# Deeper ring for the dense one-hot buffers with an earlier build lead, and relocation of the table_halves staging buffer in SBUF

A Trainium2 kernel in raw Bass, reviewed for correctness before it was run.

## The reference

~~~python
import numpy as np
import jax
import jax.numpy as jnp
def _softmax(x, axis=-1):
    return jax.nn.softmax(x, axis=axis)
def _gelu(x):
    return jax.nn.gelu(x, approximate=True)
def _silu(x):
    return jax.nn.silu(x)
def _sigmoid(x):
    return jax.nn.sigmoid(x)
def _layernorm(x, axis=-1, eps=1e-05):
    m = jnp.mean(x, axis=axis, keepdims=True)
    v = jnp.var(x, axis=axis, keepdims=True)
    return (x - m) / jnp.sqrt(v + eps)
def _scatter_add(tgt, idx, src, axis=0):
    return tgt.at[idx].add(src)
def _segment_sum(src, seg, n):
    return jax.ops.segment_sum(src, seg, n)
kernel_name = 'mk_gnn_resnorm_d2_gnn_r8_24da74'
def setup_inputs(seed: int=0):
    np.random.seed(seed)
    _w = jnp.asarray
    def _rec_inputs():
        import jax
        import jax.numpy as jnp
        _gk = jax.random.key(seed)
        x = -0.000202 + 1 * jax.random.normal(jax.random.fold_in(_gk, 1), (6250, 128), jnp.float32)
        _s = jax.random.randint(jax.random.fold_in(_gk, 2), (100000,), 0, 6250, jnp.int32)
        _d = jax.random.randint(jax.random.fold_in(_gk, 3), (100000,), 0, 6250, jnp.int32)
        _loop = jnp.arange(6250, dtype=jnp.int32)
        src = jnp.concatenate([_s, _d, _loop])
        dst = jnp.concatenate([_d, _s, _loop])
        _o = jnp.argsort(dst, stable=True)
        src = src[_o]
        dst = dst[_o]
        edge_type_5 = jax.random.randint(jax.random.fold_in(_gk, 12), (206250,), 0, 5, jnp.int32)
        node_type_3 = jax.random.randint(jax.random.fold_in(_gk, 13), (6250,), 0, 3, jnp.int32)
        return (x, src, dst, edge_type_5, node_type_3)
    x, src, dst, edge_type_5, node_type_3 = _rec_inputs()
    def _L0_gnn_setup():
        import jax, jax.numpy as jnp
        import numpy as np
        N_NODES = 6250
        N_EDGES = 75000
        HIDDEN = 128
        def _sage_conv(x, src, dst, Wl, bl, Wr):
            msg_sum = jax.ops.segment_sum(x[src], dst, num_segments=N_NODES)
            deg = jax.ops.segment_sum(jnp.ones((src.shape[0],), x.dtype), dst, num_segments=N_NODES)
            agg = msg_sum / jnp.maximum(deg, 1.0)[:, None]
            return agg @ Wl.T + bl + x @ Wr.T
        key = jax.random.key(seed)
        ks = jax.random.split(key, 8)
        x = jax.random.normal(ks[0], (N_NODES, HIDDEN), dtype=jnp.float32)
        edge_index = jax.random.randint(ks[1], (2, N_EDGES), 0, N_NODES, dtype=jnp.int32)
        s = 1.0 / np.sqrt(HIDDEN)
        W1l = jax.random.uniform(ks[2], (HIDDEN, HIDDEN), jnp.float32, -s, s)
        b1l = jax.random.uniform(ks[3], (HIDDEN,), jnp.float32, -s, s)
        W1r = jax.random.uniform(ks[4], (HIDDEN, HIDDEN), jnp.float32, -s, s)
        W2l = jax.random.uniform(ks[5], (HIDDEN, HIDDEN), jnp.float32, -s, s)
        b2l = jax.random.uniform(ks[6], (HIDDEN,), jnp.float32, -s, s)
        W2r = jax.random.uniform(ks[7], (HIDDEN, HIDDEN), jnp.float32, -s, s)
        return {'x': x, 'edge_index': edge_index, 'W1l': W1l, 'b1l': b1l, 'W1r': W1r, 'W2l': W2l, 'b2l': b2l, 'W2r': W2r}
    _L0_gnn_all = _L0_gnn_setup()
    _L0_gnn_in = {k: v for k, v in _L0_gnn_all.items() if k in ('W1l', 'b1l', 'W1r', 'W2l', 'b2l', 'W2r')}
    del _L0_gnn_all
    def _L1_gnn_setup():
        import jax, jax.numpy as jnp
        import numpy as np
        N = 6250
        E = 125000
        R = 5
        IN = 128
        TD = 128
        H = 128
        OUT = 128
        NT = 3
        D0 = IN + TD
        def rgcn_conv(x, src, dst, etype, W, root, bias):
            n = x.shape[0]
            seg = dst * R + etype
            x_src = x[src]
            agg = jax.ops.segment_sum(x_src, seg, num_segments=n * R)
            cnt = jax.ops.segment_sum(jnp.ones((src.shape[0],), x.dtype), seg, num_segments=n * R)
            agg = jnp.where(cnt[:, None] > 0, agg / jnp.maximum(cnt, 1.0)[:, None], 0.0)
            agg = agg.reshape(n, R, -1)
            return jnp.einsum('nrd,rdk->nk', agg, W) + x @ root + bias
        key = jax.random.key(seed)
        ks = jax.random.split(key, 16)
        s = 0.05
        return {'x': jax.random.normal(ks[0], (N, IN), jnp.float32), 'node_type': jax.random.randint(ks[1], (N,), 0, NT), 'edge_index': jax.random.randint(ks[2], (2, E), 0, N), 'edge_type': jax.random.randint(ks[3], (E,), 0, R), 'node_emb': jax.random.normal(ks[4], (NT, TD), jnp.float32) * s, 'W1': jax.random.normal(ks[5], (R, D0, D0), jnp.float32) * s, 'root1': jax.random.normal(ks[6], (D0, D0), jnp.float32) * s, 'b1': jnp.zeros((D0,), jnp.float32), 'W2': jax.random.normal(ks[7], (R, D0, H), jnp.float32) * s, 'root2': jax.random.normal(ks[8], (D0, H), jnp.float32) * s, 'b2': jnp.zeros((H,), jnp.float32), 'W3': jax.random.normal(ks[9], (R, H, OUT), jnp.float32) * s, 'root3': jax.random.normal(ks[10], (H, OUT), jnp.float32) * s, 'b3': jnp.zeros((OUT,), jnp.float32)}
    _L1_gnn_all = _L1_gnn_setup()
    _L1_gnn_in = {k: v for k, v in _L1_gnn_all.items() if k in ('node_emb', 'W1', 'root1', 'b1', 'W2', 'root2', 'b2', 'W3', 'root3', 'b3')}
    del _L1_gnn_all
    return {'x': x, 'src': src, 'dst': dst, 'edge_type_5': edge_type_5, 'node_type_3': node_type_3, 'L0_gnn_W1l': _L0_gnn_in['W1l'], 'L0_gnn_b1l': _L0_gnn_in['b1l'], 'L0_gnn_W1r': _L0_gnn_in['W1r'], 'L0_gnn_W2l': _L0_gnn_in['W2l'], 'L0_gnn_b2l': _L0_gnn_in['b2l'], 'L0_gnn_W2r': _L0_gnn_in['W2r'], 'L1_gnn_node_emb': _L1_gnn_in['node_emb'], 'L1_gnn_W1': _L1_gnn_in['W1'], 'L1_gnn_root1': _L1_gnn_in['root1'], 'L1_gnn_b1': _L1_gnn_in['b1'], 'L1_gnn_W2': _L1_gnn_in['W2'], 'L1_gnn_root2': _L1_gnn_in['root2'], 'L1_gnn_b2': _L1_gnn_in['b2'], 'L1_gnn_W3': _L1_gnn_in['W3'], 'L1_gnn_root3': _L1_gnn_in['root3'], 'L1_gnn_b3': _L1_gnn_in['b3']}
def reference(x, src, dst, edge_type_5, node_type_3, L0_gnn_W1l, L0_gnn_b1l, L0_gnn_W1r, L0_gnn_W2l, L0_gnn_b2l, L0_gnn_W2r, L1_gnn_node_emb, L1_gnn_W1, L1_gnn_root1, L1_gnn_b1, L1_gnn_W2, L1_gnn_root2, L1_gnn_b2, L1_gnn_W3, L1_gnn_root3, L1_gnn_b3):
    import jax
    import jax.numpy as jnp
    def _L0_gnn_ref(x, edge_index, W1l, b1l, W1r, W2l, b2l, W2r):
        import jax, jax.numpy as jnp
        import numpy as np
        N_NODES = 6250
        N_EDGES = 75000
        HIDDEN = 128
        def _sage_conv(x, src, dst, Wl, bl, Wr):
            msg_sum = jax.ops.segment_sum(x[src], dst, num_segments=N_NODES)
            deg = jax.ops.segment_sum(jnp.ones((src.shape[0],), x.dtype), dst, num_segments=N_NODES)
            agg = msg_sum / jnp.maximum(deg, 1.0)[:, None]
            return agg @ Wl.T + bl + x @ Wr.T
        src, dst = (edge_index[0], edge_index[1])
        h = jax.nn.relu(_sage_conv(x, src, dst, W1l, b1l, W1r))
        out = _sage_conv(h, src, dst, W2l, b2l, W2r)
        return out
    def _L1_gnn_ref(x, node_type, edge_index, edge_type, node_emb, W1, root1, b1, W2, root2, b2, W3, root3, b3):
        import jax, jax.numpy as jnp
        import numpy as np
        N = 6250
        E = 125000
        R = 5
        IN = 128
        TD = 128
        H = 128
        OUT = 128
        NT = 3
        D0 = IN + TD
        def rgcn_conv(x, src, dst, etype, W, root, bias):
            n = x.shape[0]
            seg = dst * R + etype
            x_src = x[src]
            agg = jax.ops.segment_sum(x_src, seg, num_segments=n * R)
            cnt = jax.ops.segment_sum(jnp.ones((src.shape[0],), x.dtype), seg, num_segments=n * R)
            agg = jnp.where(cnt[:, None] > 0, agg / jnp.maximum(cnt, 1.0)[:, None], 0.0)
            agg = agg.reshape(n, R, -1)
            return jnp.einsum('nrd,rdk->nk', agg, W) + x @ root + bias
        src, dst = (edge_index[0], edge_index[1])
        h = jnp.concatenate([x, node_emb[node_type]], axis=-1)
        h = jax.nn.relu(rgcn_conv(h, src, dst, edge_type, W1, root1, b1))
        h = jax.nn.relu(rgcn_conv(h, src, dst, edge_type, W2, root2, b2))
        h = rgcn_conv(h, src, dst, edge_type, W3, root3, b3)
        return jax.nn.relu(h)
    edge_index = jnp.stack([src, dst])
    x = _layernorm(x + _L0_gnn_ref(x, edge_index, L0_gnn_W1l, L0_gnn_b1l, L0_gnn_W1r, L0_gnn_W2l, L0_gnn_b2l, L0_gnn_W2r), axis=-1)
    x = _layernorm(x + _L1_gnn_ref(x, node_type_3, edge_index, edge_type_5, L1_gnn_node_emb, L1_gnn_W1, L1_gnn_root1, L1_gnn_b1, L1_gnn_W2, L1_gnn_root2, L1_gnn_b2, L1_gnn_W3, L1_gnn_root3, L1_gnn_b3), axis=-1)
    return x
_drawn_inputs = setup_inputs
def setup_inputs(seed=0):
    import zlib
    import numpy as np
    out = dict(_drawn_inputs(seed))
    spreads = {'L1_gnn_b1': (0.0, 0.1), 'L1_gnn_b2': (0.0, 0.1), 'L1_gnn_b3': (0.0, 0.1)}
    factors = {}
    for name, (base, spread) in spreads.items():
        noise = np.random.default_rng([zlib.crc32(name.encode()), seed]).standard_normal(out[name].shape)
        drawn = base * np.exp(spread * noise) if base else spread * noise
        out[name] = jnp.asarray(drawn.astype(out[name].dtype))
    for name, factor in factors.items():
        out[name] = (out[name] * factor).astype(out[name].dtype)
    return out
~~~

## The kernel before

This version passed the check below.

Parts that the change does not touch are left out, as marked.

~~~python
from contextlib import ExitStack
import concourse.bass as bass
from concourse import mybir
P = 128
N_NODES = 6250
N_EDGES = 206250
FEAT = 128
WIDE = 256
RELATIONS = 5
NODE_TYPES = 3
EPS = 1e-5
NODE_TILES = -(-N_NODES // P)
NODES_PADDED = NODE_TILES * P
LAST_NODES = N_NODES - (NODE_TILES - 1) * P
EDGE_TILES = -(-N_EDGES // P)
EDGE_BLOCKS = -(-EDGE_TILES // P)
FULL_BLOCKS = EDGE_TILES // P
LAST_ROWS = N_EDGES // P - FULL_BLOCKS * P
LAST_EDGES = N_EDGES % P
TILES_PADDED = EDGE_BLOCKS * P
PAIRS = NODES_PADDED // 2
REAL_PAIRS = N_NODES // 2
PAIR_BLOCKS = -(-PAIRS // P)
PAIRS_PADDED = PAIR_BLOCKS * P
SPAN_BLOCKS = 5
SPANS = PAIR_BLOCKS // SPAN_BLOCKS
SPAN = SPAN_BLOCKS * P
assert SPANS * SPAN_BLOCKS == PAIR_BLOCKS and REAL_PAIRS * 2 == N_NODES
PIECES = 3
PLANES = NODE_TILES + 1
REAL_COLS = 2 * NODE_TILES
PAIR_COLS = 2 * PLANES
REL_COLS = 2 * NODE_TILES * RELATIONS
EXACT = 16
CHUNK_TILES = 3
CHUNK = CHUNK_TILES * P
CHUNKS = -(-NODE_TILES // CHUNK_TILES)
UNIT = 8
BATCH = 4
COUNT_UNITS = 3
CONVS = 3
GROUP = 4
GROUPS = EDGE_TILES // GROUP
assert GROUP * GROUPS == EDGE_TILES
SPREAD = 24
GROUP_COLS = SPREAD * RELATIONS
WINDOW_TILES = 2
WINDOW = WINDOW_TILES * P
RING = 2 * WINDOW
MESSAGES = 3
ROW = PIECES * FEAT
TYPE_WORDS = 4
TYPED_ROW = TYPE_WORDS + ROW
HALVES = 2
DENSE_ROW = HALVES * FEAT
MARGIN = 4
EDGES_A_NODE = N_EDGES / N_NODES
CHUNKS_DENSE = 7
DENSE_CHUNKS = (0, 7, 7)
DENSE_TILES = 4
DENSE_COLS = DENSE_TILES * P
DENSE_FIRST = NODE_TILES - CHUNKS_DENSE * DENSE_TILES
DENSE_PAIRS = CHUNKS_DENSE * DENSE_COLS // 2
FIRST_DENSE_PAIR = DENSE_FIRST * P // 2
FIRST_DENSE_SPAN = FIRST_DENSE_PAIR // SPAN
SPAN_PAIRS = [slice(max(FIRST_DENSE_PAIR, s * SPAN) - FIRST_DENSE_PAIR, min(PAIRS, (s + 1) * SPAN) - FIRST_DENSE_PAIR) for s in range(SPANS)]
STAGE_NODES = 32
STAGE_PAIRS = STAGE_NODES // 2
STAGES = CHUNKS_DENSE * DENSE_COLS // STAGE_NODES
CHUNK_STAGES = DENSE_COLS // STAGE_NODES
REL_BATCHES = DENSE_PAIRS // BATCH
COUPLES = DENSE_PAIRS // 2
STAGE_COUPLES = STAGE_PAIRS // 2
EMB_ROWS = (RELATIONS + 1) * NODE_TYPES
SLICE_TILES = (13, 12, 12, 12)
SLICES = len(SLICE_TILES)
SLICE_FIRST = [sum(SLICE_TILES[:n]) for n in range(SLICES)]
SLICE_RING = 3
PIECE_TILES = 7
PIECE_BLOCKS = NODE_TILES // PIECE_TILES
PIECE_RING = PIECE_BLOCKS
TASK_STEPS = NODE_TILES * HALVES
LOT_TILES = 2
LOT_RING = 3
LOTS = [(n, at, min(at + LOT_TILES, SLICE_TILES[n])) for n in range(SLICES) for at in range(0, SLICE_TILES[n], LOT_TILES)]
TASK_LOTS = len(LOTS)
LOT_OF_TILE = [l for l, (n, first, end) in enumerate(LOTS) for _ in range(first, end)]
LAST_LOTS = [max(l for l in range(TASK_LOTS) if LOTS[l][0] == n) for n in range(SLICES)]
# ... lines 89 to 147 left out
PLANS = [Plan(v) for v in range(CONVS)]
GROUPS_BEFORE = [sum(p.groups for p in PLANS[:v]) for v in range(CONVS + 1)]
WINDOWS_BEFORE = [sum(p.windows for p in PLANS[:v]) for v in range(CONVS + 1)]
TASKS_BEFORE = [sum(len(p.tasks) for p in PLANS[:v]) for v in range(CONVS + 1)]
BLOCKS_BEFORE = [0, 0, RELATIONS * PIECE_BLOCKS, (RELATIONS + 1) * PIECE_BLOCKS]
def chunk_tiles(c):
    return min(CHUNK_TILES, NODE_TILES - c * CHUNK_TILES)
def resnorm_gnn(nc, a, out):
    f32, f32r, i32, bf16, f16, f8 = mybir.dt.float32, mybir.dt.float32r, mybir.dt.int32, mybir.dt.bfloat16, mybir.dt.float16, mybir.dt.float8e4
    ALU, ACT, AX = mybir.AluOpType, mybir.ActivationFunctionType, mybir.AxisListType
    ds = bass.ds
    dram = lambda name, shape, dt=f32: nc.dram_tensor(name, shape, dt).ap()
# ... lines 160 to 178 left out
    GATHERED = [table_1, table_2.rearrange("n (r f) -> (n r) f", r=RELATIONS), table_3]
    ROWS = [TYPED_ROW, ROW, ROW]
    ctx = ExitStack()
    with ctx:
        sem = lambda name: ctx.enter_context(nc.semaphore(name))
        low_banks = [ctx.enter_context(nc.psum_tensor(f"bank{n}", [P, 512], f32)) for n in range(2)]
        couple_banks = [ctx.enter_context(nc.psum_tensor(f"couple_bank{n}", [P, 2, 512], f32)) for n in range(2)]
        high_banks = [ctx.enter_context(nc.psum_tensor(f"bank{n}", [P, 512], f32)) for n in range(6, 8)]
        bank = low_banks + [pair[:, n, :] for pair in couple_banks for n in range(2)] + high_banks
        SIZE = {f32: 4, f32r: 4, i32: 4, bf16: 2, f16: 2, f8: 1}
        FIRST, END = 16512, 229344
# ... lines 190 to 201 left out
        CONST = 0
# ... lines 203 to 210 left out
        X_BYTES = NODE_TILES * PIECES * P * 2
        A_BYTES = PLANES * CHUNK * 2
# ... lines 213 to 216 left out
        CODES = X2 + X_BYTES
        (lo_code, q_code, rd_code), HOT = lay(CODES, ("lo_code", [P, PAIRS, 2], f16), ("q_code", [P, PAIRS, 2], f16), ("rd_code", [P, PAIRS], f16))
        (lo_hot, q_hot, rd_hot), FIN = lay(HOT, ("lo_hot", [P, 2, UNIT, P], bf16), ("q_hot", [P, 2, UNIT, PAIR_COLS], bf16), ("rd_hot", [P, 2, UNIT, 2 * RELATIONS], bf16))
        FIN = max(FIN, HOT + 7680)
# ... lines 221 to 243 left out
        REL_CODE = passed_end + PAIR_BLOCKS * P * 4 - 2 * DENSE_PAIRS * 4
        (rel_code, lo_plain), rel_code_end = lay(REL_CODE, ("rel_code", [P, DENSE_PAIRS], f32), ("lo_plain", [P, DENSE_PAIRS], f32))
        REL_CODE_CHUNK = (REL_CODE - X2) // (PIECES * P * 2) // CHUNK_TILES
        assert REL_CODE >= X2 + CHUNK_TILES * PIECES * P * 2 and rel_code_end <= passed_end + PAIR_BLOCKS * P * 4
        assert slots_end <= CODES
        X_ROWS = X2 + X_BYTES - NODE_TILES * P * 4
# ... lines 250 to 257 left out
        EMB_AT = 32
# ... lines 259 to 262 left out
        (count_of,), count_of_end = lay(weights_end, ("count_of", [P, RELATIONS, NODE_TILES], f32))
        (x1_T, typed_rows), codes_end = lay(CODES, ("x1_T", [P, NODES_PADDED], f32), ("typed_rows", [P, 2, CHUNK_TILES, TYPED_ROW], bf16))
        (w1_low, w1_root_low, count_all), low_end = lay(
            HOT, ("w1_low", [P, RELATIONS, WIDE], f32), ("w1_root_low", [P, WIDE], f32), ("count_all", [P, NODE_TILES * RELATIONS], f32))
        assert count_of_end <= A0 and codes_end <= HOT and low_end <= FIN
        (table_rows,), _ = lay(HOT, ("table_rows", [P, 2, RELATIONS * ROW], bf16))
        RING_COLS = (RING + SPREAD) * RELATIONS
        (inverse, h_wide), _ = lay(FIN, ("inverse", [P, 2, WINDOW * RELATIONS], f32), ("h_wide", [P, 2, CHUNK], f32))
        (scaled, rest_w, messages, group_hot, root_part, ring), ring_end = lay(
            A0, ("scaled", [P, RELATIONS, WINDOW], f32), ("rest_w", [P, RELATIONS * FEAT], f32),
            ("messages", [P, MESSAGES, GROUP, TYPED_ROW], bf16), ("group_hot", [P, MESSAGES, GROUP, GROUP_COLS], bf16), ("root_part", [P, NODES_PADDED], f32), ("ring", [P, 2, RING_COLS], f32))
        sums, type_sums = ring[:, 0, :], ring[0:NODE_TYPES, 1, :]
        all_end = ring_end - RING_COLS * 4
        (type_scaled, types_in, node_hot), types_end = lay(
            ring_end, ("type_scaled", [EMB_AT + EMB_ROWS, RELATIONS, WINDOW], f32),
            ("types_in", [NODE_TYPES, 2, WINDOW], i32), ("node_hot", [NODE_TYPES, WINDOW], f32))
        (lo_dense_hot, rel_hot, stage), stage_end = lay(
            types_end, ("lo_dense_hot", [P, 2, BATCH, P], bf16), ("rel_hot", [P, 2, BATCH, REL_COLS], bf16),
            ("stage", [P, 2, RELATIONS * NODE_TILES, STAGE_NODES], f8))
        (table_halves, first_x1), first_x1_end = lay(stage_end, ("table_halves", [P, 2, RELATIONS * DENSE_ROW], f32r), ("first_x1", [P, 2, WINDOW], f32))
        (lo_dense, rel_dense), rel_dense_end = lay(CODES, ("lo_dense", [P, DENSE_PAIRS], f32), ("rel_dense", [P, DENSE_PAIRS], f32))
        (iota_rel_i,), iota_rel_end = lay(types_end + 2048, ("iota_rel_i", [P, REL_COLS], i32))
        assert first_x1_end <= CODES and rel_dense_end <= CODES + NODES_PADDED * 4
        PIECE_BYTES, LOT_BYTES = PIECE_TILES * DENSE_ROW * 4, LOT_TILES * DENSE_COLS * 4
        piece_homes = [all_end + n * PIECE_BYTES for n in range(2)]
        lot_homes = [0, 0, all_end + 2 * PIECE_BYTES]
        assert lot_homes[2] + LOT_BYTES <= types_end
        (slices,), slices_end = lay(types_end, ("slices", [P, SLICE_RING, SLICE_TILES[0] * DENSE_COLS], f8))
        assert slices_end <= stage_end
        piece_homes += [slices_end + n * PIECE_BYTES for n in range(PIECE_RING - 2)]
        lot_homes[0:2] = [piece_homes[-1] + PIECE_BYTES + n * LOT_BYTES for n in range(2)]
        pieces = [lay(o, (f"pieces{n}", [P, PIECE_TILES, DENSE_ROW], f32r))[0][0] for n, o in enumerate(piece_homes)]
        lots = [lay(o, (f"lots{n}", [P, LOT_TILES, CHUNK_STAGES, STAGE_NODES], f32r))[0][0] for n, o in enumerate(lot_homes)]
        (inverse_of,), inverse_of_end = lay(lot_homes[1] + LOT_BYTES, ("inverse_of", [P, 2, DENSE_COLS], f32))
        assert inverse_of_end <= HOT
        TILE_BYTES, LATER_BYTES = -(-EDGE_TILES * 4 // 32) * 32, -(-GROUP * PLANS[1].groups * 4 // 32) * 32
        (relation_acc, w3, w3_root), dense_end = lay(
            X1, ("relation_acc", [P, CHUNKS_DENSE, DENSE_COLS], f32), ("w3", [P, RELATIONS, FEAT], f32), ("w3_root", [P, FEAT], f32))
        dense_scaled = [lay(weights_end - (2 - n) * TILE_BYTES + LATER_BYTES, (f"dense_scaled{n}", [P, DENSE_COLS], f32))[0][0] for n in range(2)]
        assert dense_end <= weights_end - 2 * TILE_BYTES and LATER_BYTES + DENSE_COLS * 4 <= TILE_BYTES
        (x1_window,), _ = lay(X1, ("x1_window", [P, 2, WINDOW], f32))
        (rel_rows, out_rows), rel_rows_end = lay(weights_end, ("rel_rows", [P, GROUP * PLANS[1].groups], i32), ("out_rows", [P, WINDOW_TILES, P], f32))
# ... lines 305 to 320 left out
        X_SLICES = 7
        X_SLICE = NODE_TILES // X_SLICES
        assert X_SLICE * X_SLICES == NODE_TILES
        FILLS = [("w", 0, 4)] + [(what, b, min(4, EDGE_BLOCKS - b)) for what in ("dst", "typ", "src") for b in range(0, EDGE_BLOCKS, 4)] + [("types", 0, 1)]
        TILE_FILLS = len(FILLS) - 2
        FILL_BANKS = [1, 2, 3]
        COUNT_BANK_P, TYPES_BANK = 0, 7
        bases_at = bank[TYPES_BANK][:, 64:64 + GROUPS]
        CODE_BANKS = [5, 6, 4]
        def prep_sync(sp):
# ... lines 331 to 351 left out
            for n, name in enumerate(["L1_gnn_b2", "L1_gnn_b3"]):
                sp.dma_start(bias[:, 4 + n:5 + n], a[name].rearrange("(p o) -> p o", o=1)).then_inc(bias_in, 16)
            sp.dma_start(emb_T[:, :], a["L1_gnn_node_emb"].rearrange("t p -> p t"), allow_slow_non_contiguous=True).then_inc(bias_in, 16)
            sp.wait_ge(packed, 1)
            sp.dma_start(words_d.rearrange("(b r) c -> r b c", r=P), word_i[:, :, :]).then_inc(words_out, 16)
# ... lines 357 to 452 left out
        def prep_tensor(pe):
# ... lines 454 to 482 left out
            pe.wait_ge(prep_kept, 1 + TILE_FILLS)
            pe.matmul(bases_at, ones_row[0:1, :], dst_T[0:1, 0:EDGE_TILES:GROUP], start=True, stop=True).then_inc(bases_psum, 1)
            def turn_span(s):
                pe.wait_ge(span_coded, s + 1)
# ... lines 487 to 513 left out
        def prep_vector(vec):
# ... lines 515 to 521 left out
            vec.tensor_scalar(ident16[:, :], iota_i[:, 0, :], j_col[:, 0:1], None, ALU.is_equal)
            vec.tensor_scalar(ident[:, :], iota_i[:, 0, :], j_col[:, 0:1], None, ALU.is_equal).then_inc(consts_made, 1)
            step(vec.tensor_scalar(j_real[:, :], j_col[:, :], 1.0, None, ALU.add))
            step(vec.scalar_tensor_tensor(out=j_real[:, :], in0=j_col[:, :], scalar=float(REAL_PAIRS), in1=j_real[:, :], op0=ALU.is_lt, op1=ALU.mult))
# ... lines 526 to 540 left out
            vec.wait_ge(packed, 1)
            vec.tensor_reduce(flags[:, 0:1], dst_next[:, :, :], AX.XY, ALU.max).then_inc(order_checked, 1)
            vec.wait_ge(order_checked, 1)
            vec.memset(q_hot[:, :, :, REAL_COLS:PAIR_COLS], 1.0)
# ... lines 545 to 610 left out
            def flags_of_slots():
                step(vec.tensor_scalar(tile_i[:, :], slot_words[:, :, P], 17, None, ALU.logical_shift_right))
                step(vec.tensor_tensor(within[:, :], tile_i[:, :], j_real[:, :], ALU.is_equal))
                vec.tensor_reduce(flags[:, 5:6], within[:, :], AX.X, ALU.max).then_inc(flags_made, 1)
            def types_of_nodes():
                vec.wait_ge(prep_psum, len(FILLS))
# ... lines 617 to 642 left out
        SECOND = [CHUNKS - 1, CHUNKS - 2] + list(range(CHUNKS - 2))
        TASKS = [(0, c) for c in range(CHUNKS)] + [(1, c) for c in SECOND]
        SLOTS = len(TASKS) + 2
        TICKS = 24
        assert CHUNK // 2 == TICKS * UNIT and CHUNKS % 2 == 1
        HALF = [c % 2 for c in range(CHUNKS)]
        units_of = lambda c: chunk_tiles(c) * P // 2 // UNIT
        units_before = lambda c: c * TICKS
        UNITS = units_before(CHUNKS - 1) + units_of(CHUNKS - 1)
        groups_of = lambda c: -(-units_of(c) // COUNT_UNITS)
        groups_before = lambda c: c * (TICKS // COUNT_UNITS)
        STEPS = NODE_TILES * PIECES
        BUILD_BANKS, SUM_BANKS, FIN_BANKS = (0, 1, 2, 3), (4, 5), (6, 7)
        COUNT_COLS = slice(BATCH * PAIR_COLS, BATCH * PAIR_COLS + UNIT * 2 * RELATIONS)
        assert COUNT_COLS.stop <= 512 and UNIT == 2 * BATCH
        units_kept = lambda c, n: units_before(c) + min(units_of(c), (n + 1) * COUNT_UNITS)
        SPANS_AT = {(0, 4 + 5 * n): n + 1 for n in range(SPANS - 1)}
        RELS_AT = {(at[0], at[1] + 2): n for at, n in SPANS_AT.items() if n >= FIRST_DENSE_SPAN}
        FLAGS_AT, TYPES_AT = (0, 23), (1, 6)
        CROWD_TICK = 3
        GATHER_AT, BAD_AT = (CHUNKS + 2, 18), (CHUNKS + 3, 2)
        LOADED = [c for c in SECOND if c < CHUNKS - 2]
# ... lines 665 to 667 left out
        def sage_sync(sp):
# ... lines 669 to 676 left out
            for s in range(SLOTS):
# ... lines 678 to 744 left out
                if CHUNKS <= k < len(TASKS):
# ... lines 746 to 750 left out
                    sp.wait_ge(x1_kept, k - CHUNKS + 1)
                    sp.dma_start(x1_d[:, c * CHUNK:c * CHUNK + tiles * P], x1_T[:, c * CHUNK:c * CHUNK + tiles * P]).then_inc(x1_spilled, 16)
        def sage_tensor(pe, turn_span, turn_rel):
            def build(s, u):
# ... lines 755 to 794 left out
            def finish(k, tick):
# ... lines 796 to 799 left out
                if conv == 0:
# ... lines 801 to 806 left out
                    if tick == 3:
# ... lines 808 to 810 left out
                        pe.matmul(odd[:, 0:cols], w_T[:, 0, :], mean[:, 0:cols], start=True, stop=False)
                        pe.matmul(odd[:, 0:cols], w_T[:, 1, :], x_T[:, 0:cols], start=False, stop=True).then_inc(sage_psum, 1)
                    if tick == 6:
                        pe.wait_ge(h_made, k + 1)
                        pe.matmul(even[:, 0:cols], w_T[:, 3, :], h_T[:, 0:cols], start=True, stop=True)
                        turn(odd, tiles, lambda t: h_T[:, t * P:(t + 1) * P]).then_inc(back_psum, 1)
                else:
                    seen = k - CHUNKS
                    if tick == 3:
# ... lines 820 to 822 left out
                        pe.wait_ge(x1_kept, seen)
                        pe.matmul(odd[:, 0:cols], w_T[:, 2, :], mean[:, 0:cols], start=True, stop=True).then_inc(sage_psum, 1)
                    if tick == 6:
                        pe.wait_ge(summed_up, seen + 1)
# ... lines 827 to 832 left out
            for s in range(SLOTS):
                k = s - 1
                for u in range(TICKS):
# ... lines 836 to 849 left out
                    if s == CHUNKS + 3 and u == TICKS - 1:
# ... lines 851 to 853 left out
                        for n in range(3):
                            cols = slice(n * 512, min((n + 1) * 512, RELATIONS * WIDE))
                            pe.matmul(bank[BUILD_BANKS[n]][0:NODE_TYPES, 0:cols.stop - cols.start], emb_T[:, :], low[:, cols], start=True, stop=True)
                        pe.matmul(bank[BUILD_BANKS[3]][0:NODE_TYPES, 0:WIDE], emb_T[:, :], w1_root_low[:, :], start=True, stop=True).then_inc(emb_psum, 1)
        def sage_scalar(act, keep_span, keep_rel):
            def evict(n):
# ... lines 860 to 944 left out
        def sage_vector(vec, span_codes, flags_of_slots, types_of_nodes):
            step = step_of(vec)
            def onehots(s, u):
# ... lines 948 to 959 left out
                vec.tensor_tensor(rd_hot[:, i % 2, :, :], iota_rd[:, :].unsqueeze(1).broadcast_to([P, UNIT, 2 * RELATIONS]),
                                  rd_code[:, pairs].unsqueeze(2).broadcast_to([P, UNIT, 2 * RELATIONS]), ALU.is_equal).then_inc(hot_made, 1)
            def degrees(s, n):
                g = groups_before(s) + n
# ... lines 964 to 1044 left out
            def crowded(c):
                cols = min(chunk_tiles(c) * P, N_NODES - c * CHUNK)
                vec.wait_ge(evicted, (units_before(c) + units_of(c)) * 2)
                if c:
                    vec.wait_ge(crowd_checked, c)
                vec.tensor_tensor(crowd[:, 0:cols], crowd[:, 0:cols], adjacency[HALF[c]][:, NODE_TILES, 0:cols], ALU.max).then_inc(crowd_checked, 1)
            def gather_flags():
                vec.wait_ge(crowd_checked, CHUNKS)
                step(vec.tensor_reduce(flags[:, 6:7], crowd[:, :], AX.X, ALU.max))
                step(vec.tensor_scalar(flags[:, 6:7], flags[:, 6:7], float(EXACT), None, ALU.is_ge))
                vec.tensor_reduce(flags[:, 7:8], flags[:, 0:7], AX.X, ALU.max).then_inc(flags_gathered, 1)
            def bad_flag():
                vec.wait_ge(flags_psum, 1)
# ... lines 1058 to 1060 left out
            for s in range(SLOTS):
# ... lines 1062 to 1081 left out
                if s == CHUNKS + 4:
                    vec.wait_ge(counts_in, 16)
                    vec.tensor_scalar(count_all[:, :], count_all[:, :], 1.0, None, ALU.max).then_inc(inverse_made, 1)
                    vec.wait_ge(inverse_made, 1)
                    vec.reciprocal(count_all[:, :], count_all[:, :]).then_inc(inverse_made, 1)
# ... lines 1087 to 1098 left out
        emb_in, typed_in = sem("emb_in"), sem("typed_in")
        rel_hot_made, rel_psum, stage_out = sem("rel_hot_made"), sem("rel_psum"), [sem(f"stage_out{n}") for n in range(2)]
        rel_evicted = sem("rel_evicted")
        rel_rows_in, w3_in = sem("rel_rows_in"), sem("w3_in")
        slice_in, piece_in = [sem(f"slice_in{n}") for n in range(2)], [sem(f"piece_in{n}") for n in range(3)]
        dense_marks, dense_kept, part_psum = sem("dense_marks"), sem("dense_kept"), sem("part_psum")
        lots_by_act = sem("lots_by_act")
        first_x1_in = [sem(f"first_x1_in{n}") for n in range(2)]
        inverse_of_in, x1_in = [sem(f"inverse_of_in{n}") for n in range(2)], [sem(f"x1_in{n}") for n in range(2)]
        LEAD = 2
        SUM_BANKS_G, DENSE_BANKS, WIDE_BANK, ROOT_BANK, TABLE_BANKS = (0, 1), (2, 3), 4, 5, (6, 7)
        PART_BANKS = TABLE_BANKS
        WIDE_1, ROOT_1 = bank[6][:, 0:2 * WINDOW], bank[6][:, 0:WINDOW]
        TABLES_1 = (bank[7][:, 0:3 * P], bank[6][:, WINDOW:WINDOW + 2 * P])
        TYPE_COLS = 128
        FIRST_CUT = 3 * P
        REL_TICK = 2
        BUILD_HALVES = PLANS[0].half_ticks - 2 * (REL_TICK + 1) - 4
        couple_half = lambda j: 2 * (REL_TICK + 1) + j * BUILD_HALVES // COUPLES
        couples_at, batches_at = {}, {}
        for j in range(COUPLES + 3):
            couples_at.setdefault(couple_half(j), []).append(j)
        for b in range(REL_BATCHES):
            batches_at.setdefault(couple_half(2 * b) - 1, []).append(b)
        assert BATCH == 4 and couple_half(COUPLES + 2) < PLANS[0].half_ticks and all(couple_half(2 * b - 3) < couple_half(2 * b) - 1 for b in range(2, REL_BATCHES))
        iota_rel = bank[5][:, 0:REL_COLS]
        emb_all, typed_all = emb_1[EMB_AT:EMB_AT + EMB_ROWS, 0:WIDE], type_scaled[EMB_AT:EMB_AT + EMB_ROWS, 0, :]
        WINDOWS_1, FINS_2, FINS_3 = PLANS[0].windows, len(PLANS[1].fins), len(PLANS[2].fins)
        assert PLANS[2].fins[-1] == ("chunk", 2 * CHUNKS_DENSE - 1)
        OUTS = FINS_3 + 1
        TILES_OUT = [len(range(n, NODE_TILES, 2)) for n in range(2)]
        ring_window = lambda v, w: slice(w % 2 * WINDOW * RELATIONS, (w % 2 * WINDOW + window_cols(v, w)) * RELATIONS)
        window_cols = lambda v, w: min(WINDOW_TILES, PLANS[v].tiles - w * WINDOW_TILES) * P
        SPILL = slice(RING * RELATIONS, RING_COLS)
        conv_of = lambda i: max(v for v in range(CONVS) if GROUPS_BEFORE[v] <= i)
        marks_of = lambda v, tiles: TASKS_BEFORE[v] * NODE_TILES + tiles
        lots_at = [{} for _ in PLANS]
        for v, plan in enumerate(PLANS):
            for u, half in enumerate(plan.lot_at):
                lots_at[v].setdefault(half, []).append(TASKS_BEFORE[v] * TASK_LOTS + u)
        def lots_made(lot):
            return lots_by_act, lot + 1
        def expand(engine, copy, lot):
            n, first, end = LOTS[lot % TASK_LOTS]
            J = lot // TASK_LOTS * SLICES + n
# ... lines 1144 to 1149 left out
        def conv_sync(sp):
            def load_inverse(v, w):
# ... lines 1152 to 1157 left out
                if v == 0:
# ... lines 1159 to 1163 left out
                    if w >= 2:
                        sp.wait_ge(window_psum, w - 1)
                    sp.dma_start(first_x1[:, w % 2, 0:window_cols(0, w)], x1_d[:, w * WINDOW:w * WINDOW + window_cols(0, w)]).then_inc(first_x1_in[w % 2], 16)
            def load_slice(v, j):
                J = TASKS_BEFORE[v] * SLICES + j
# ... lines 1169 to 1175 left out
            def load_block(v, m):
                M = BLOCKS_BEFORE[v] + m
# ... lines 1178 to 1185 left out
            def load_inverse_of(v, k):
                K = TASKS_BEFORE[v] + k
# ... lines 1188 to 1197 left out
            sp.wait_ge(inverse_out, 32)
            sp.wait_ge(x1_spilled, 16 * CHUNKS)
            sp.dma_start(lo_dense[:, :], lo_d).then_inc(dense_codes_in, 16)
            sp.dma_start(rel_dense[:, :], rel_d).then_inc(dense_codes_in, 16)
            for n in range(2):
                sp.wait_ge(typed_out[n], 16 * len(range(n, CHUNKS, 2)))
# ... lines 1204 to 1210 left out
            for w in range(WINDOWS_1):
                first = w * WINDOW
                if w == WINDOWS_1 - 1:
                    sp.wait_ge(rel_hot_made, REL_BATCHES)
                    sp.wait_ge(rel_psum, COUPLES)
                    for n in range(2):
                        sp.wait_ge(stage_out[n], 16 * SLICES * (STAGES // 2))
# ... lines 1218 to 1225 left out
                for t in range(PLANS[0].tiles_of(w)):
                    n = w * WINDOW_TILES + t
                    sp.wait_ge(low_made, ROW_SPLITS + n + 1)
                    sp.dma_start(table_2[first + t * P:first + (t + 1) * P, :], table_rows[:, n % 2, :]).then_inc(rows_out[n % 2], 16)
                    sp.dma_start(dense_2[first + t * P:first + (t + 1) * P, :], table_halves[:, n % 2, :].bitcast(f32)).then_inc(rows_out[n % 2], 16)
                if w + 2 < WINDOWS_1:
                    load_inverse(0, w + 2)
            sp.wait_ge(table_psum, NODE_TILES)
            for n in range(2):
                sp.wait_ge(rows_out[n], 32 * TILES_OUT[n])
            for m in range(3):
                load_block(1, m)
# ... lines 1238 to 1278 left out
        def conv_pool(pool):
# ... lines 1280 to 1285 left out
            for v in range(CONVS):
                if v == 0:
                    pool.wait_ge(rgcn_in, 80)
                elif v == 1:
                    pool.wait_ge(rel_rows_in, 16)
                    for n in range(2):
                        pool.wait_ge(rows_out[n], 32 * TILES_OUT[n])
                else:
                    for n in range(2):
# ... lines 1295 to 1304 left out
        def conv_tensor(pe):
# ... lines 1306 to 1318 left out
                if v == 0:
                    for t in range(GROUP):
                        mm = pe.matmul(to[:, TYPE_COLS:TYPE_COLS + GROUP_COLS], messages[:, i % MESSAGES, t, 0:P], group_hot[:, i % MESSAGES, t, :],
                                       start=(t == 0), stop=(t == GROUP - 1))
                mm.then_inc(group_psum, 1)
            def build(j):
                b, m = divmod(2 * j, BATCH)
                if m == 0:
                    pe.wait_ge(rel_hot_made, b + 1)
                if j:
                    pe.wait_ge(rel_evicted, j)
                for q in range(2):
                    mm = pe.matmul(couple_banks[0][:, q, 0:REL_COLS], lo_dense_hot[:, b % 2, m + q, :], rel_hot[:, b % 2, m + q, :], start=True, stop=True)
                mm.then_inc(rel_psum, 1)
            def dense(v, step):
                plan = PLANS[v]
                k, at = divmod(step, TASK_STEPS)
                tile, half = divmod(at, HALVES)
                K, lot = TASKS_BEFORE[v] + k, (TASKS_BEFORE[v] + k) * TASK_LOTS + LOT_OF_TILE[tile]
                n, first, end = LOTS[LOT_OF_TILE[tile]]
                within = tile - SLICE_FIRST[n] - first
                M = BLOCKS_BEFORE[v] + (plan.tasks[k][1] * PIECE_BLOCKS if plan.by_relation else 0) + tile // PIECE_TILES
                if at == 0 and K >= 2:
                    pe.wait_ge(dense_kept, K - 1)
                if within == 0 and half == 0:
# ... lines 1344 to 1350 left out
            def part(k):
                K = TASKS_BEFORE[2] + k
# ... lines 1353 to 1369 left out
            def finish(v, i, n):
# ... lines 1371 to 1374 left out
                if v == 0:
                    if n == 1:
# ... lines 1377 to 1384 left out
                        for half in range(2):
# ... lines 1386 to 1390 left out
                            pe.matmul(to[half], w1_root[:, f_cols[half]], first_x1[:, w % 2, 0:cols], start=False, stop=False)
                        pe.matmul(to[1], emb_all[:, f_cols[1]], typed_all[:, 0:cols], start=False, stop=True).then_inc(window_psum, 1)
                    if n == 3:
                        pe.wait_ge(wide_made, w + 1)
# ... lines 1395 to 1401 left out
                elif v == 1:
                    if n == 2:
# ... lines 1404 to 1408 left out
                        for t in range(tiles):
                            pe.transpose(bank[ROOT_BANK][:, t * P:(t + 1) * P], h_wide[:, 1, t * P:(t + 1) * P], ident[:, :])
                        pe.matmul(bank[TABLE_BANKS[0]][:, 0:cols], w3_root[:, :], h_wide[:, 1, 0:cols], start=True, stop=True).then_inc(h2_turned, 1)
                else:
                    if n == 1 and kind == "window":
# ... lines 1414 to 1441 left out
        def evict(act, j):
            u, m = divmod(j, STAGE_COUPLES)
            act.wait_ge(rel_psum, j + 1)
            if m == 0 and u >= 2:
                act.wait_ge(stage_out[u % 2], 16 * SLICES * (u // 2))
# ... lines 1447 to 1449 left out
        def conv_scalar(act):
# ... lines 1451 to 1459 left out
            def row_pieces(w, t, step):
                n = w * WINDOW_TILES + t
                rows = table_rows[:, n % 2, :].rearrange("p (r k f) -> p r k f", r=RELATIONS, f=P)
                if step == 0:
                    act.wait_ge(table_psum, n + 1)
                    if n >= 2:
                        act.wait_ge(rows_out[n % 2], 32 * (n // 2))
                    halves = table_halves[:, n % 2, :].rearrange("p (r k f) -> p r k f", r=RELATIONS, f=P)
                    for b, at_r, count in ((0, 0, 3), (1, 3, 2)):
# ... lines 1469 to 1474 left out
            def finish(v, i, n):
# ... lines 1476 to 1499 left out
                elif v == 1:
# ... lines 1501 to 1506 left out
                    if n == 3:
                        act.wait_ge(h2_turned, i + 1)
                        if i == 0:
                            for m in range(2):
                                act.wait_ge(rows_out[m], 32 * TILES_OUT[m])
                        if i >= 2:
                            act.wait_ge(h2_out[i % 2], 32 * (i // 2))
# ... lines 1514 to 1516 left out
                    if n == 5:
                        act.wait_ge(rest_made, H2_SPLITS + i + 1)
                        act.copy(rows[:, :, 1, :], rest_w[:, 0:cols].rearrange("p (t f) -> p t f", f=P)).then_inc(middle_made, 1)
                        act.dma_start(dense_3[nodes, :].rearrange("(t p) f -> p t f", p=P), h2_halves[:, i % 2, 0:tiles * DENSE_ROW].rearrange("p (t f) -> p t f", f=DENSE_ROW).bitcast(f32)).then_inc(h2_out[i % 2], 16)
                    if n == 7:
                        act.wait_ge(low_made, H2_SPLITS + i + 1)
# ... lines 1523 to 1526 left out
                        act.wait_ge(variance, CHUNKS + i + 1)
                        act.activation(rstd[:, 0:tiles], moments[:, 0:tiles, 1], ACT.Sqrt, bias=eps[:, 0:1]).then_inc(deviation, 1)
                    if n == 7:
                        act.wait_ge(normed, CHUNKS + i + 1)
                        if i + 1 < FINS_3:
                            act.dma_start(out[nodes, :].rearrange("(t p) f -> p t f", p=P), out_rows[:, 0:tiles, :]).then_inc(out_stored, 16)
                        else:
                            whole = N_NODES - LAST_NODES - first
                            act.dma_start(out[first:first + whole, :].rearrange("(t p) f -> p t f", p=P), out_rows[:, 0:tiles - 1, :]).then_inc(out_stored, 16)
                            act.dma_start(out[first + whole:N_NODES, :], out_rows[0:LAST_NODES, tiles - 1, :]).then_inc(out_stored, 16)
            for v in range(CONVS):
                plan = PLANS[v]
                if v == 1:
                    act.wait_ge(x1_spilled, 16 * CHUNKS)
                    act.wait_ge(window_psum, WINDOWS_1)
                for half in range(plan.end):
                    if v == 0:
                        for j in couples_at.get(half, []):
                            if j < COUPLES:
                                evict(act, j)
                            if j - 3 >= 0 and (j - 3) % STAGE_COUPLES == STAGE_COUPLES - 1:
                                store_stage((j - 3) // STAGE_COUPLES)
                    for lot in lots_at[v].get(half, []):
                        expand(act, act.copy, lot).then_inc(lots_by_act, 1)
                    for i, n in plan.step_at.get(half, []):
                        finish(v, i, n)
        def conv_vector(vec):
            step = step_of(vec)
            def onehots(i):
                g = i - GROUPS_BEFORE[conv_of(i)]
                if i >= MESSAGES:
                    vec.wait_ge(group_psum, i - MESSAGES + 1)
                shape = [P, GROUP, GROUP_COLS // 2, 2]
                vec.tensor_tensor(group_hot[:, i % MESSAGES, :, :].rearrange("p k (c t) -> p k c t", t=2),
                                  iota16[:, 0:GROUP_COLS].rearrange("p (c t) -> p c t", t=2).unsqueeze(1).broadcast_to(shape),
                                  group_code[:, g * GROUP:(g + 1) * GROUP, :].unsqueeze(2).broadcast_to(shape), ALU.is_equal).then_inc(group_hot_made, 1)
            def dense_onehots(b):
                if b >= 2:
                    vec.wait_ge(rel_psum, (b - 1) * BATCH // 2)
                for m in range(BATCH):
                    vec.tensor_scalar(lo_dense_hot[:, b % 2, m, :], iota16[:, :], lo_dense[:, b * BATCH + m:b * BATCH + m + 1], None, ALU.is_equal)
                    op = vec.tensor_scalar(rel_hot[:, b % 2, m, :], iota_rel, rel_dense[:, b * BATCH + m:b * BATCH + m + 1], None, ALU.is_equal)
                op.then_inc(rel_hot_made, 1)
            def add(v, g):
                i = GROUPS_BEFORE[v] + g
                base = vec.value_load(base_i[0:1, g:g + 1], min_val=0, max_val=(RING - 1) * RELATIONS)
                vec.wait_ge(group_psum, i + 1)
                if i:
                    vec.wait_ge(sums_added, i)
                from_bank = bank[SUM_BANKS_G[i % 2]]
                if v == 0:
                    both = from_bank[:, 0:2 * TYPE_COLS].rearrange("p (k c) -> p k c", k=2)[:, :, 0:GROUP_COLS]
                    vec.tensor_tensor(ring[:, :, ds(base, GROUP_COLS)], ring[:, :, ds(base, GROUP_COLS)], both, ALU.add).then_inc(sums_added, 1)
                else:
                    vec.tensor_tensor(ring[:, 0, ds(base, GROUP_COLS)], ring[:, 0, ds(base, GROUP_COLS)], from_bank[:, 0:GROUP_COLS], ALU.add).then_inc(sums_added, 1)
            def dense_out(v, k):
                K = TASKS_BEFORE[v] + k
# ... lines 1584 to 1639 left out
            def finish(v, i, n):
# ... lines 1641 to 1646 left out
                if v == 0:
                    if n == 0:
                        scale(v, w)
                        vec.wait_ge(types_window_in[w % 2], 16 * (w // 2 + 1))
                        known = min(cols, N_NODES - w * WINDOW)
                        vec.tensor_scalar(node_hot[:, 0:known], types_in[:, w % 2, 0:known], j_col[0:NODE_TYPES, 0:1], None, ALU.is_equal).then_inc(nodes_spread, 1)
                    if n == 5:
                        row_pieces(w, 0, 0)
# ... lines 1655 to 1683 left out
                else:
                    if n == 0 and kind == "window":
                        scale(v, w)
                    if n == 2:
# ... lines 1688 to 1698 left out
                        step(vec.tensor_tensor(h_wide[:, 0, 0:cols], from_bank[:, 0:cols], root_part[:, nodes], ALU.add))
                        vec.scalar_tensor_tensor(out=h_wide[:, 0, 0:cols], in0=h_wide[:, 0, 0:cols], scalar=0.0, in1=x1_window[:, i % 2, 0:cols], op0=ALU.max, op1=ALU.add).then_inc(last_sum, 1)
                    if n == 4:
                        vec.wait_ge(last_turned, i + 1)
# ... lines 1703 to 1750 left out
        SEGMENTS = NODES_PADDED * RELATIONS
# ... lines 1752 to 1757 left out
        GENERAL_COUNTS = (dst_in, typ_in, src_in, next_in, x_in, types_in_s, bias_in, words_out, packed, order_checked, in_float, types_float, prep_psum,
# ... lines 1759 to 1761 left out
        GENERAL = [
# ... lines 1763 to 1771 left out
        TILE_LOADS = [0] + [2 + (not p["first"]) * p["outs"] + (p.get("residual") is not None) for p in GENERAL[1:]]
        TILE_STORES = [0] + [p["outs"] for p in GENERAL[1:]]
        WEIGHT_LOADS = [0] + [0 if "sage" in p else 2 for p in GENERAL[1:]]
        before = lambda counts, n: sum(counts[:n])
        GATHERING = [0] + [1] * (len(GENERAL) - 1)
        def general_scalar(act):
# ... lines 1778 to 1791 left out
            EMB_ROWS = 16 * P
# ... lines 1793 to 1799 left out
            EMB_DONE = t * EMB_ROWS + 16 * LAST_NODES
# ... lines 1801 to 1871 left out
        def general_tensor(pe):
            pe.sem_inc(general_entered, 1)
            pe.wait_ge(general_ready, 1)
            EMB_DONE = 16 * N_NODES
# ... lines 1876 to 1903 left out
        def general_vector(vec):
# ... lines 1905 to 1910 left out
            SPLIT_STEPS = 5
            FINISH = 2
            steps_before = lambda n: sum(EDGE_TILES * SPLIT_STEPS + 1 + (NODE_TILES * FINISH if m else 4) for m in range(n))
            for n, p in enumerate(GENERAL):
                R = p["relations"]
# ... lines 1916 to 1948 left out
                if n == 0:
                    vec.tensor_reduce(g_deg[:, :], g_sums[:, :].rearrange("p (d r) -> p d r", r=RELATIONS), AX.X, ALU.add).then_inc(gs_step, 1)
                    vec.wait_ge(gs_step, after + 1)
                    vec.tensor_scalar(g_sums[:, :], g_sums[:, :], 1.0, None, ALU.max).then_inc(gs_step, 1)
                    vec.tensor_scalar(g_deg[:, :], g_deg[:, :], 1.0, None, ALU.max).then_inc(gs_step, 1)
                    vec.wait_ge(gs_step, after + 3)
                    vec.reciprocal(g_deg[:, :], g_deg[:, :]).then_inc(gs_step, 1)
# ... lines 1956 to 1960 left out
                with vec.Fori(0, NODE_TILES) as t:
# ... lines 1962 to 1969 left out
                    if p.get("residual") is not None:
                        vec.wait_ge(gs_back, before_back(n) + t + 1)
                        if p["relu"]:
                            vec.scalar_tensor_tensor(out=g_res_rows[:, :], in0=bank[3][:, 0:P], scalar=0.0, in1=g_res_rows[:, :], op0=ALU.max, op1=ALU.add).then_inc(gs_step, 1)
                        else:
                            vec.tensor_tensor(g_res_rows[:, :], bank[3][:, 0:P], g_res_rows[:, :], ALU.add).then_inc(gs_step, 1)
# ... lines 1976 to 2023 left out
_INS = ['x', 'src', 'dst', 'edge_type_5', 'node_type_3', 'L0_gnn_W1l', 'L0_gnn_b1l', 'L0_gnn_W1r', 'L0_gnn_W2l', 'L0_gnn_b2l',
        'L0_gnn_W2r', 'L1_gnn_node_emb', 'L1_gnn_W1', 'L1_gnn_root1', 'L1_gnn_b1', 'L1_gnn_W2', 'L1_gnn_root2', 'L1_gnn_b2',
        'L1_gnn_W3', 'L1_gnn_root3', 'L1_gnn_b3']
def kernel(**inputs):
# ... lines 2028 to 2033 left out
    for name in _INS:
        v = np.ascontiguousarray(inputs[name])
        arrays[f"in_{name}"] = v
        aps[name] = nc.dram_tensor(f"in_{name}", v.shape, mb.dt.from_np(v.dtype), kind="ExternalInput").ap()
    out = nc.dram_tensor("out", (N_NODES, FEAT), mb.dt.float32, kind="ExternalOutput").ap()
# ... lines 2039 to 2041 left out
~~~

## The change

The dense adjacency build gets three slots instead of two for `lo_dense_hot` and `rel_hot`. VectorE can then make each batch of one-hots three half-ticks ahead of the matmul that uses it, instead of one. To pay for the third slot, `table_halves` moves out of the area behind `stage` into the dead `x1_T` space behind `lo_dense` and `rel_dense`. ScalarE's waits move with it: `x1_spilled` is awaited before the first convolution, and all of `rows_out` before the second.

~~~diff
--- before.py
+++ after.py
@@ -68,8 +68,9 @@
 STAGE_PAIRS = STAGE_NODES // 2
 STAGES = CHUNKS_DENSE * DENSE_COLS // STAGE_NODES
 CHUNK_STAGES = DENSE_COLS // STAGE_NODES
 REL_BATCHES = DENSE_PAIRS // BATCH
+HOT_RING = 3
 COUPLES = DENSE_PAIRS // 2
 STAGE_COUPLES = STAGE_PAIRS // 2
 EMB_ROWS = (RELATIONS + 1) * NODE_TYPES
 SLICE_TILES = (13, 12, 12, 12)
@@ -276,12 +277,13 @@
         (type_scaled, types_in, node_hot), types_end = lay(
             ring_end, ("type_scaled", [EMB_AT + EMB_ROWS, RELATIONS, WINDOW], f32),
             ("types_in", [NODE_TYPES, 2, WINDOW], i32), ("node_hot", [NODE_TYPES, WINDOW], f32))
         (lo_dense_hot, rel_hot, stage), stage_end = lay(
-            types_end, ("lo_dense_hot", [P, 2, BATCH, P], bf16), ("rel_hot", [P, 2, BATCH, REL_COLS], bf16),
+            types_end, ("lo_dense_hot", [P, HOT_RING, BATCH, P], bf16), ("rel_hot", [P, HOT_RING, BATCH, REL_COLS], bf16),
             ("stage", [P, 2, RELATIONS * NODE_TILES, STAGE_NODES], f8))
-        (table_halves, first_x1), first_x1_end = lay(stage_end, ("table_halves", [P, 2, RELATIONS * DENSE_ROW], f32r), ("first_x1", [P, 2, WINDOW], f32))
-        (lo_dense, rel_dense), rel_dense_end = lay(CODES, ("lo_dense", [P, DENSE_PAIRS], f32), ("rel_dense", [P, DENSE_PAIRS], f32))
+        (first_x1,), first_x1_end = lay(stage_end, ("first_x1", [P, 2, WINDOW], f32))
+        (lo_dense, rel_dense, table_halves), rel_dense_end = lay(
+            CODES, ("lo_dense", [P, DENSE_PAIRS], f32), ("rel_dense", [P, DENSE_PAIRS], f32), ("table_halves", [P, 2, RELATIONS * DENSE_ROW], f32r))
         (iota_rel_i,), iota_rel_end = lay(types_end + 2048, ("iota_rel_i", [P, REL_COLS], i32))
         assert first_x1_end <= CODES and rel_dense_end <= CODES + NODES_PADDED * 4
         PIECE_BYTES, LOT_BYTES = PIECE_TILES * DENSE_ROW * 4, LOT_TILES * DENSE_COLS * 4
         piece_homes = [all_end + n * PIECE_BYTES for n in range(2)]
@@ -1112,16 +1114,17 @@
         TABLES_1 = (bank[7][:, 0:3 * P], bank[6][:, WINDOW:WINDOW + 2 * P])
         TYPE_COLS = 128
         FIRST_CUT = 3 * P
         REL_TICK = 2
+        HOT_LEAD = 3
         BUILD_HALVES = PLANS[0].half_ticks - 2 * (REL_TICK + 1) - 4
         couple_half = lambda j: 2 * (REL_TICK + 1) + j * BUILD_HALVES // COUPLES
         couples_at, batches_at = {}, {}
         for j in range(COUPLES + 3):
             couples_at.setdefault(couple_half(j), []).append(j)
         for b in range(REL_BATCHES):
-            batches_at.setdefault(couple_half(2 * b) - 1, []).append(b)
-        assert BATCH == 4 and couple_half(COUPLES + 2) < PLANS[0].half_ticks and all(couple_half(2 * b - 3) < couple_half(2 * b) - 1 for b in range(2, REL_BATCHES))
+            batches_at.setdefault(max(0, couple_half(2 * b) - HOT_LEAD), []).append(b)
+        assert BATCH == 4 and couple_half(COUPLES + 2) < PLANS[0].half_ticks and all(couple_half(2 * (b - HOT_RING) + 1) < couple_half(2 * b) - HOT_LEAD for b in range(HOT_RING, REL_BATCHES))
         iota_rel = bank[5][:, 0:REL_COLS]
         emb_all, typed_all = emb_1[EMB_AT:EMB_AT + EMB_ROWS, 0:WIDE], type_scaled[EMB_AT:EMB_AT + EMB_ROWS, 0, :]
         WINDOWS_1, FINS_2, FINS_3 = PLANS[0].windows, len(PLANS[1].fins), len(PLANS[2].fins)
         assert PLANS[2].fins[-1] == ("chunk", 2 * CHUNKS_DENSE - 1)
@@ -1327,9 +1330,9 @@
                     pe.wait_ge(rel_hot_made, b + 1)
                 if j:
                     pe.wait_ge(rel_evicted, j)
                 for q in range(2):
-                    mm = pe.matmul(couple_banks[0][:, q, 0:REL_COLS], lo_dense_hot[:, b % 2, m + q, :], rel_hot[:, b % 2, m + q, :], start=True, stop=True)
+                    mm = pe.matmul(couple_banks[0][:, q, 0:REL_COLS], lo_dense_hot[:, b % HOT_RING, m + q, :], rel_hot[:, b % HOT_RING, m + q, :], start=True, stop=True)
                 mm.then_inc(rel_psum, 1)
             def dense(v, step):
                 plan = PLANS[v]
                 k, at = divmod(step, TASK_STEPS)
@@ -1535,11 +1538,14 @@
                             act.dma_start(out[first:first + whole, :].rearrange("(t p) f -> p t f", p=P), out_rows[:, 0:tiles - 1, :]).then_inc(out_stored, 16)
                             act.dma_start(out[first + whole:N_NODES, :], out_rows[0:LAST_NODES, tiles - 1, :]).then_inc(out_stored, 16)
             for v in range(CONVS):
                 plan = PLANS[v]
+                if v == 0:
+                    act.wait_ge(x1_spilled, 16 * CHUNKS)
                 if v == 1:
-                    act.wait_ge(x1_spilled, 16 * CHUNKS)
                     act.wait_ge(window_psum, WINDOWS_1)
+                    for n in range(2):
+                        act.wait_ge(rows_out[n], 32 * TILES_OUT[n])
                 for half in range(plan.end):
                     if v == 0:
                         for j in couples_at.get(half, []):
                             if j < COUPLES:
@@ -1560,13 +1566,13 @@
                 vec.tensor_tensor(group_hot[:, i % MESSAGES, :, :].rearrange("p k (c t) -> p k c t", t=2),
                                   iota16[:, 0:GROUP_COLS].rearrange("p (c t) -> p c t", t=2).unsqueeze(1).broadcast_to(shape),
                                   group_code[:, g * GROUP:(g + 1) * GROUP, :].unsqueeze(2).broadcast_to(shape), ALU.is_equal).then_inc(group_hot_made, 1)
             def dense_onehots(b):
-                if b >= 2:
-                    vec.wait_ge(rel_psum, (b - 1) * BATCH // 2)
+                if b >= HOT_RING:
+                    vec.wait_ge(rel_psum, (b - HOT_RING + 1) * BATCH // 2)
                 for m in range(BATCH):
-                    vec.tensor_scalar(lo_dense_hot[:, b % 2, m, :], iota16[:, :], lo_dense[:, b * BATCH + m:b * BATCH + m + 1], None, ALU.is_equal)
-                    op = vec.tensor_scalar(rel_hot[:, b % 2, m, :], iota_rel, rel_dense[:, b * BATCH + m:b * BATCH + m + 1], None, ALU.is_equal)
+                    vec.tensor_scalar(lo_dense_hot[:, b % HOT_RING, m, :], iota16[:, :], lo_dense[:, b * BATCH + m:b * BATCH + m + 1], None, ALU.is_equal)
+                    op = vec.tensor_scalar(rel_hot[:, b % HOT_RING, m, :], iota_rel, rel_dense[:, b * BATCH + m:b * BATCH + m + 1], None, ALU.is_equal)
                 op.then_inc(rel_hot_made, 1)
             def add(v, g):
                 i = GROUPS_BEFORE[v] + g
                 base = vec.value_load(base_i[0:1, g:g + 1], min_val=0, max_val=(RING - 1) * RELATIONS)
~~~

## The check

The check is the build for the chip, then a run in the instruction-level simulator with its race detector on. The run must end, and the outputs must be finite and agree with the reference within bounds. The ways it can end:

A. it passes
B. a data race: two accesses to the same memory (SBUF, PSUM or DRAM) that nothing orders, a PSUM bank conflict among them
C. a semaphore race: a wait that different increments can meet, or an increment or clear that is not ordered with a wait and can change what the wait sees
D. deadlock or hang: instructions wait on each other for ever, whether the build finds the cycle, the simulator stops, or the run times out
E. NaN or inf turns up in an output or on the way
F. wrong values: finite, but they differ from the reference by more than the check allows
G. a read of memory that was never written or still holds another tile's data, or an access out of bounds
H. the build refuses the kernel: no space, an operand or instruction that the hardware rules do not allow, or a check of the builder such as low-precision accumulation
I. the chip stops the program with an error

## The review, before the run

**Space.**
- `lo_dense_hot` takes 3072 bytes, `rel_hot` 11760 (padded to 11776) and `stage` 15680. `stage_end` is therefore `types_end` + 30528, where it was + 25568.
- `first_x1` ends at + 32576, where the old end was + 37856, so `first_x1_end <= CODES` gets easier.
- At CODES, 7168 + 7168 + 10240 = 24576, which is at most 25088. The second half of that assert holds.
- `slices_end` is + 19968, still below `stage_end`.

**Ring slots.** Batch b reuses the slot of b-3, whose last couple is 2b-5. `vec.wait_ge(rel_psum, (b - HOT_RING + 1) * BATCH // 2)` waits for 2b-4 increments, which is couples 0 to 2b-5 and so exact. The matmul side uses the same `b % HOT_RING` and still waits `rel_hot_made` b+1. The totals, 448 batches and 896 couples, are unchanged for SP's waits.

**Schedule and deadlock.**
- With 403 groups and two halves each, `half_ticks` would be about 806 and `BUILD_HALVES` about 796, or 0.888 halves per couple.
- Five couples span 4 or 5 halves, more than `HOT_LEAD` = 3, so the assert holds.
- VectorE waits only for couples in a strictly earlier half, by 1 or 2 halves. The old pair (three couples, lead one) left the same gap.
- Batch 0 moves from half 5 to half 3. This is safe only if the `dense_codes_in` wait and the `iota_rel` fill precede the loop or are tied to the batch. That code is not shown.

**iota_rel_i.** It sits at `types_end` + 2048 to 4008. It now lies under `lo_dense_hot` slot 2 and `rel_hot` slot 0, instead of `rel_hot` slot 0 alone. Every `rel_hot` write reads `iota_rel`, so its conversion must already be done. Slot 2 is first written at batch 2. Safe.

**table_halves against x1_T.** The spill DMAs read `x1_T`, and ScalarE now waits `act.wait_ge(x1_spilled, 16 * CHUNKS)` before convolution 0. The increments come from the sage phase and need nothing from `conv_scalar`, so no cycle arises. `lo_dense` and `rel_dense` do not share bytes with it.

**table_halves against convolution 1.**
- Lots 0 and 1 (`types_end` + 55808 to 64000) are written by ScalarE. If the A buffers and X2 are contiguous, CODES is at `types_end` + 39840 and `table_halves` covers 54176 to 64416, so the two overlap. The new `rows_out` wait orders them.
- All row pieces are issued within `plan.end` of convolution 0, and SP's stores need nothing from ScalarE's convolution 1. The wait cannot hang.
- Piece 6 overlaps too, but `load_block` follows SP's own `rows_out` waits.
- `stage` and `first_x1` at their new offsets fall under slices and pieces.

**Least trusted place.** On the same estimate `inverse_of` slot 0 starts at + 64000, so its first 416 bytes lie on the tail of `table_halves` slot 1. Before the change `inverse_of` overlapped only the tail of `x1_T` and `typed_rows`, which SP had waited out before the window loop. If it is issued after that wait, as `load_block` is, it is ordered. The result is needed only at the end of a dense task, so a late load is plausible. The author has also evidently traced the neighbouring lots.

**Counts on rows_out.** There are two DMAs of 16 per tile, so 32 per tile. The final totals match `32 * TILES_OUT[n]`, and no later increment can satisfy the wait early.

**Numerics, dtypes and PSUM.** The values computed are the same. `table_halves` stays f32r and its store still bitcasts to f32. The build keeps `couple_banks[0]` with the `rel_evicted` wait. In convolution 0, bank 5 holds only `iota_rel`, as far as the shown bank assignments go.

Chances: A 0.74, B 0.14, C 0.01, D 0.04, E 0.01, F 0.02, G 0.02, H 0.02, I 0.00.

Forecast: A.

## The result

The version passed the check. It also gave the right result on a Trainium2 chip.

## An earlier try

An earlier version of this change failed with a data race:

~~~text
RaceCondition: Single-core race (core 0)
READ(table_halves_158) without proper synchronization with prior op WRITE(lots0_168) which is Activation instruction #3074, but this READ is only synchronized with Activation instructions through #3073. The current op is SDMA packets on HWDGE queue of SP (qSPDynamicHW) engines 0,1,2,3,4,5,6,7,8,9,10,11,12,13,14,15 (#640 on engine 0).
Prior Instruction I-18338 : ACT TensorCopy wait:S[slice_in0]>=16 out=[dt.float32r@lots0_168_set:[[1024, 128], [32, 16], [512, 2], [1, 32]]] in=[dt.float8e4@slices_160_set:[[19968, 128], [416, 16], [1, 64]]]  update:S[lots_by_act]++1
Current Instruction I-1327 :  SP DMACopy out=[dt.float32@dense_2_set+7864320:[[1280, 128], [1, 1280]]] in=[dt.float32@table_halves_158_set:[[2560, 128], [1, 1280]]] queue=qSPDynamicHW mode=Copy oob_is_err=True cce_op=AluOpType.bypass single_packet=False ant_dge_precooked=True  update:S[rows_out0]+=16
~~~

From that version to this one:

~~~diff
--- before.py
+++ after.py
@@ -1537,18 +1537,20 @@
                             whole = N_NODES - LAST_NODES - first
                             act.dma_start(out[first:first + whole, :].rearrange("(t p) f -> p t f", p=P), out_rows[:, 0:tiles - 1, :]).then_inc(out_stored, 16)
                             act.dma_start(out[first + whole:N_NODES, :], out_rows[0:LAST_NODES, tiles - 1, :]).then_inc(out_stored, 16)
             for v in range(CONVS):
                 plan = PLANS[v]
                 if v == 0:
                     act.wait_ge(x1_spilled, 16 * CHUNKS)
                 if v == 1:
                     act.wait_ge(window_psum, WINDOWS_1)
+                    for n in range(2):
+                        act.wait_ge(rows_out[n], 32 * TILES_OUT[n])
                 for half in range(plan.end):
                     if v == 0:
                         for j in couples_at.get(half, []):
                             if j < COUPLES:
                                 evict(act, j)
                             if j - 3 >= 0 and (j - 3) % STAGE_COUPLES == STAGE_COUPLES - 1:
                                 store_stage((j - 3) // STAGE_COUPLES)
                     for lot in lots_at[v].get(half, []):
                         expand(act, act.copy, lot).then_inc(lots_by_act, 1)
~~~

## Which parts matter

Each of these was run through the same check:

- the change without its part at lines 1331 to 1331 (from `mm = pe.matmul(couple_banks[0][:, q, 0:REL_COLS], lo_dense_hot[:, b % `) of the kernel before: failed with a data race ("RaceCondition: Single-core race (core 0) / READ(rel_hot_153) without proper synchronization with prior op WRITE(rel_hot_153) which is DVE instruction #1880, but this READ is only synchronized with DVE instructions through #1876. / Prior Instruction I-81075 : DVE TensorScalarPtr out=[dt.bfloat16@rel_hot_153_set:[[5880, 128], [1, 490]]] in=[dt.float32@couple_bank1_set+512:[[1024, 128], [1, 490]], dt.float32@rel_dense_157_set+12:[[1792, 128], [1, 1]]] op0=AluOpType.is_equal reverse0=False op1=AluOpType.bypass reverse1=False apply_transpose=False is_tensor_s")
- the change without its part at lines 1539 to 1568 (from `if v == 1:`) of the kernel before: read memory that it had not written, or went out of bounds ("RuntimeError: Attempt to read data for sbuf tensor lo_dense_hot_152 (id: 109) accessed memory that's potentially conflicting with /   - iota_rel_i_159 (line 196, ")

## Why

**Hot ring, writer and reader.** Batch b occupies slot `b % HOT_RING` on both sides. VectorE may overwrite that slot only after `vec.wait_ge(rel_psum, (b - HOT_RING + 1) * BATCH // 2)`. For b = 3 this waits for 2, which is couples 0 and 1, all of batch 0. In general it waits for couples up to 2b-5, the last couple of batch b-3. In the other direction PE waits `pe.wait_ge(rel_hot_made, b + 1)`.

The run without the matmul edit shows how tightly the two sides are tied. With `b % 2` kept on PE, batches 0 and 1 still read the right slots, but batch 2 reads slot 0. Slot 0 is batch 3's target, and batch 3 waits only for batch 0's couples. The message fits: the prior write goes to `rel_hot` offset 0 and takes its scalar from `rel_dense` column 12, which is batch 3, m = 0.

The opposite mismatch also failed. That run also undid ScalarE's new waits. It put VectorE back to two slots while PE used three, so PE's batch 2 read a slot nobody had written. The tool named `lo_dense_hot` in conflict with `iota_rel_i`. Slot 2 of `lo_dense_hot` starts at `types_end` + 2048, exactly where `iota_rel_i` is laid. In the passing version, batch 2's one-hot write claims those bytes first.

**Lead.** The reworked assert requires couple 2(b-3)+1 to lie in a strictly earlier half-tick than batch b's one-hots. The build accepted it. Raising the lead to 3 with only two slots was not run. On the review's estimate of 0.888 halves per couple, three couples span 2 or 3 halves, so the matching assert could not hold.

**table_halves against the lots.** This is where the earlier try failed. At the old place behind `stage`, `table_halves` lay under pieces, and SP loads those after its own `rows_out` waits. At the new place it lies under `lots0` and `lots1`, which ScalarE writes.

ScalarE's existing wait for all of `rows_out` sits in convolution 1 at `if n == 3:` under `if i == 0:`. The earlier try shows that this did not cover the first lot. Its race pairs a ScalarE copy into `lots0` with an SP store at `dense_2` offset 7864320. That offset is 6144 rows of 1280, so it is node tile 48, the last one, reading slot 0.

The passing version adds `act.wait_ge(rows_out[n], 32 * TILES_OUT[n])` before the half-tick loop of convolution 1. Each tile gives two stores of 16. With 25 even and 24 odd tiles the waits are 800 and 768, which are the full totals, so no unfinished store can be hidden. The passing run shows that no wait cycle arises. In ScalarE's order, the row pieces those stores need come before the wait.

**table_halves against x1_T.** The new home overlaps `x1_T`, which SP spills to `x1_d`. `act.wait_ge(x1_spilled, 16 * CHUNKS)` now stands before convolution 0, so ScalarE's first write there follows every spill.

**What stays open.** Moving the `x1_spilled` wait was never tested alone. The run that undid it also undid VectorE's ring edits, and the ring failure came first. The order might also hold through SP's own `x1_spilled` wait, `first_x1_in` and `table_psum`, but part of that path is not printed. The 416 bytes shared by `inverse_of` and `table_halves` rest on an address estimate. The passing run reported no race there, but it does not show which wait orders the two.

## On a chip

The chip run gave the right result, so no difference from the simulator appeared, but one right run does not bound timing-dependent overlap. The reuse of `table_halves` rests on the full `rows_out` counts in the code. The Trainium skill page "DMA: Bandwidth & Descriptors" states that only a DMA's full completion increment means all its data has landed.

## The review in hindsight

The forecast was right. The step that decided it was placing `table_halves` at `types_end` + 54176 to 64416 and lots 0 and 1 at + 55808 to 64000, then concluding "The new `rows_out` wait orders them." The earlier try, which lacked exactly that wait, raced on `lots0` against the `table_halves` store, which confirms both the overlap and the wait that closes it.

The exact ring count, "couples 0 to 2b-5", and the remark that the matmul uses the same `b % HOT_RING` were the other needed checks. Both runs that broke the match between the two sides failed. The placement of `iota_rel_i` under `lo_dense_hot` slot 2 also agrees with the tool message.

The least trusted place, the tail shared with `inverse_of`, reported no race in the passing run. It was a fair doubt, because the load's position could not be read.

## What to carry to other kernels

When a buffer moves to a new address, list every buffer that shares the new bytes in the phases before and after, and for each one find the wait that orders the later writer's first write. A wait on another engine helps only if the writer is in turn ordered after that wait, and a wait later on the same engine does not cover the first write. When a ring grows, change the writer's index, the reader's index and the reuse count together: each run that changed only one side failed. Before reusing a DMA's source, a safe wait is one for the full count of all the DMAs issued on that semaphore so far, when no later increment can satisfy it early.
